# A change to a kernel

A Trainium2 kernel in raw Bass. Each change is traced through the code before it is run; then its result is given, and at the end why.

## The inputs

From the reference program:

~~~python
kernel_name = 'mk_flamingo_gated_d2_seqx_r8_9c915e'
~~~

The reference program's inputs, by name, type and shape:

~~~text
x: float32 [16, 64, 512]
ctx_4096: float32 [16, 64, 512]
mask_BxSxS2_ff1: float32 [16, 64, 64]
g_xattn: float32 [2]
g_ffn: float32 [2]
L0_xattn_Wq: float32 [64, 64]
L0_xattn_bq: float32 [64]
L0_xattn_Wk: float32 [64, 64]
L0_xattn_bk: float32 [64]
L0_xattn_Wv: float32 [64, 64]
L0_xattn_bv: float32 [64]
L0_xattn_Wo: float32 [64, 64]
L0_xattn_bo: float32 [64]
L0_ffn_gate: float32 [8, 16]
L0_ffn_kernel: float32 [512, 512]
L0_ffn_bias: float32 [512]
L0_ffn_lora_A: float32 [16, 32, 512]
L0_ffn_lora_B: float32 [16, 512, 32]
L0_ffn_lora_A_shared: float32 [32, 512]
L0_ffn_lora_B_shared: float32 [512, 32]
L1_xattn_wq: float32 [512, 4096]
L1_xattn_wk: float32 [512, 1024]
L1_xattn_wv: float32 [512, 1024]
L1_xattn_wo: float32 [4096, 512]
L1_ffn_router_w: float32 [4, 512]
L1_ffn_A: float32 [4, 16, 512]
L1_ffn_B: float32 [4, 512, 16]
~~~

## The kernel

This version passes the check below. Parts that the changes do not touch are left out, as marked.

~~~python
from contextlib import ExitStack
import numpy as np
import concourse.bass as bass
from concourse import mybir
F32 = mybir.dt.float32
F32R = mybir.dt.float32r
ALU = mybir.AluOpType
ACT = mybir.ActivationFunctionType
AX_X = mybir.AxisListType.X
P = 128
BATCH, SEQ, D = 16, 64, 512
PAIRS = BATCH * SEQ // P
# ... lines 13 to 24 stand in the diff
HALF = P // RANK
GROUPS, GH, DK = 8, 4, 128
MASKED = -1e9
HUGE = 3e38
EXPERTS, ERANK = 4, 16
MID = EXPERTS * ERANK
LORA_SCALE = 4.0
ds = bass.ds
def after(eng, sem, value):
    if not isinstance(value, int) or value > 0:
        eng.wait_ge(sem, value)
def three_passes(pe, out, weights, moving, k_steps, part=None):
    last = None
    for k in part or range(k_steps):
        wh, wl = weights(k)
        mh, ml = moving(k)
        for n, (w, m) in enumerate(((wl, mh), (wh, ml), (wh, mh))):
            last = pe.matmul(out, w, m, start=(k == 0 and n == 0), stop=(k == k_steps - 1 and n == 2))
    return last
class Pool:
    def __init__(self, nc, ctx, stage):
        self.nc, self.ctx, self.stage = nc, ctx, stage
    def sb(self, name, shape, dt=F32):
        return self.ctx.enter_context(self.nc.sbuf_tensor(f"{self.stage}_{name}", shape, dt))
    def ps(self, name, shape):
        return self.ctx.enter_context(self.nc.psum_tensor(f"{self.stage}_{name}", shape, F32))
    def sem(self, name):
        return self.ctx.enter_context(self.nc.semaphore(f"{self.stage}_{name}"))
class RowNorm:
# ... lines 54 to 59 left out
    def moments_of(self, dve, src, turn):
# ... lines 61 to 68 left out
        dve.tensor_scalar(self.moments[:, 1:2], self.moments[:, 1:2], EPS, None, ALU.add).then_inc(self.steps, 1)
# ... lines 70 to 72 left out
    def root(self, pool, turn):
        pool.wait_ge(self.steps, self.STEPS * turn + 5)
        pool.tensor_tensor(self.rstd[:], self.moments[:, 1:2], self.power[:], ALU.pow).then_inc(self.rooted, 1)
    def apply(self, dve, out, src, turn):
        dve.wait_ge(self.rooted, turn + 2)
        dve.tensor_scalar(out, src, self.moments[:, 0:1], self.rstd[:], ALU.subtract, ALU.mult)\
           .then_inc(self.applied, 1)
def tile_of(x, t):
    return x[:, ds(t, 1), :].rearrange("p o d -> p (o d)")
def layer_0_attention(nc, a, x_all, ident, gates, k_dram, v_dram, ffn):
    with ExitStack() as ctx:
        al = Pool(nc, ctx, "a")
        ctx_t = al.sb("ctx_t", [P, 2, D])
        big = ffn.lora[:].rearrange("p (k h) n -> p k (h n)", k=KT)
        ctxTh = al.sb("ctxTh", [P, KT, PAIRS * P], F32R)
        ctxTl = al.sb("ctxTl", [P, KT, PAIRS * P], F32R)
        wvh = al.sb("wvh", [P, KT, GROUPS * DK], F32R)
# ... lines 90 to 134 stand in the diff
                eng.tensor_tensor(ctxTl[:, k], big[:, k], ctxTh[:, k].bitcast(F32), ALU.subtract).then_inc(done, 1)
        wk_view = a["wk"].rearrange("(k p) n -> p k n", p=P)
        x_view = a["x"].rearrange("(t p) d -> p t d", p=P)
        ctx_view = a["ctx"].rearrange("(t p) d -> p t d", p=P)
        block = ctx.enter_context(nc.Block())
        @block.sync
        def _(sp):
            def load_wk(g):
                after(sp, s["wlo"], g)
                sp.dma_start(land[:], wk_view[:, :, ds(g * DK, DK)]).then_inc(s["wk_in"], 16)
            def load_ctx(p):
                if not isinstance(p, int) or p >= 2:
                    sp.wait_ge(s["l0v"], p - 1)
# ... lines 148 to 150 left out
            def store(g):
# ... lines 152 to 154 left out
                sp.wait_ge(s["v1_ev"], g + 1)
                sp.dma_start(v_dram[:, :, ds(g, 1), :].rearrange("g p o n -> p g (o n)"),
                             vrow[:].rearrange("p h n -> p (h n)").rearrange("p (g n) -> p g n", n=DK))\
                  .then_inc(s["v_st"], 16)
            sp.dma_start(x_all[:, 0], x_view[:, 0]).then_inc(s["x0_in"], 16)
# ... lines 160 to 163 left out
            sp.dma_start(x_all[:, 1], x_view[:, 1]).then_inc(s["x1_in"], 16)
            for k in range(KT):
                sp.wait_ge(s["ctx_lo_a" if k < KT // 2 else "ctx_lo_b"], k % (KT // 2) + 1)
                sp.dma_start(big[:, k], a["wv"][k * P:k * P + P, :]).then_inc(wv_in[k], 16)
            sp.dma_start(x_all[:, 2:], x_view[:, 2:]).then_inc(s["x_in"], 16)
# ... lines 169 to 171 left out
            sp.wait_ge(s["wv_lo"], KT)
# ... lines 173 to 179 left out
            sp.wait_ge(s["k_st"], 16 * GROUPS)
            sp.wait_ge(s["v_st"], 16 * GROUPS)
        @block.scalar
        def _(act):
            act.wait_ge(s["zeroed"], 1)
# ... lines 185 to 191 stand in the diff
            def split_wk(g):
                act.wait_ge(s["wk_in"], 16 * g + 16)
                after(act, s["k1"], g)
                act.activation(wh[:], land[:], ACT.Copy).then_inc(s["whi"], 1)
            def take_tile(p):
                after(act, s["v1"], p)
# ... lines 198 to 256 stand in the diff
            act.wait_ge(s["ctx_lo_a"], KT // 2)
            act.wait_ge(s["ctx_lo_b"], KT // 2)
            take_tile(0)
            act.wait_ge(s["tab_in"], TABLES)
            act.activation(gates[:], gates[:], ACT.Tanh).then_inc(s["gate"], 1)
# ... lines 262 to 268 stand in the diff
            body(0, before=False)
# ... lines 270 to 280 stand in the diff
            pool.memset(kpad[:], 0.0).then_inc(s["zeroed"], 1)
# ... lines 282 to 287 stand in the diff
                pool.tensor_tensor(wl[:], land[:], wh[:].bitcast(F32), ALU.subtract).then_inc(s["wlo"], 1)
            def rotate_k(p, h):
                if isinstance(p, int) and p == 0 and h == 0:
                    pool.wait_ge(s["tab_in"], TABLES)
                pool.wait_ge(s["ksw"], 4 * p + 2 * h + 2)
                kv = ksw[:, h].rearrange("p (b q) -> p b q", q=SEQ)
                pool.tensor_tensor(kv, kv, sink[:].rearrange("p (o q) -> p o q", o=1)
                                   .broadcast_to([P, D // SEQ, SEQ]), ALU.mult).then_inc(s["kt2"], 1)
                pool.wait_ge(s["kt2"], 2 * p + h + 1)
                pool.wait_ge(s["kcos"], 2 * p + h + 1)
                pool.tensor_tensor(krot[:, h], krot[:, h], ksw[:, h], ALU.add).then_inc(s["kready"], 1)
            def x_update(p):
# ... lines 300 to 325 stand in the diff
            body(0, before=False)
            with pool.Fori(1, PAIRS - 1) as p:
                body(p)
            body(PAIRS - 1, more=False)
            x_update(PAIRS - 1)
        @block.vector
        def _(dve):
            def k_cos(p, h):
# ... lines 334 to 503 stand in the diff
        self.lora = al.sb("lora", [P, 2 * LORA_CHUNKS, D])
        self.lora_a, self.lora_b = self.lora[:, 0:LORA_CHUNKS], self.lora[:, LORA_CHUNKS:]
        self.a_all = al.sb("a_all", [P, KT, PAIRS, 2 * RANK])
        self.gcol = al.sb("gcol", [P, LORA_CHUNKS, PAIRS])
# ... lines 508 to 511 left out
    def mix_gates(self, dve):
        dve.wait_ge(self.loaded, 16 * self.LOADS)
        for c in range(LORA_CHUNKS):
            dve.tensor_tensor(self.mix[:, c], self.gcol[:, c].rearrange("p (b o) -> p b o", o=1)
                              .broadcast_to([P, PAIRS, RANK]),
                              self.eye_r[:].rearrange("p (o r) -> p o r", o=1).broadcast_to([P, PAIRS, RANK]),
                              ALU.mult).then_inc(self.mixed, 1)
    def effective_a(self, pe, bank, k):
        if k == 0:
            pe.wait_ge(self.mixed, LORA_CHUNKS)
        after(pe, self.a_ev, max(k - 1, 0))
        for c in range(LORA_CHUNKS):
            last = pe.matmul(bank, self.lora_a[:, c, k * P:k * P + P], self.mix[:, c].rearrange("p b r -> p (b r)"),
                             start=(c == 0), stop=(c == LORA_CHUNKS - 1))
        last.then_inc(self.a, 1)
# ... lines 527 to 537 left out
def layer_0_ffn(nc, a, x_all, ident, gates, xTh, xTl, ffn, att):
    with ExitStack() as ctx:
        al = Pool(nc, ctx, "f")
# ... lines 541 to 544 left out
        xn, xn2 = al.sb("xn", [P, D]), al.sb("xn2", [P, D])
# ... lines 546 to 653 left out
        def _(pe):
            def effective_b(h):
                for c in range(LORA_CHUNKS):
                    last = pe.matmul(out_ps[:, h], mix[:, c, h * HALF:h * HALF + HALF].rearrange("p b r -> p (b r)"),
                                     lora_b[:, c], start=(c == 0), stop=(c == LORA_CHUNKS - 1))
                last.then_inc(s["eff"], 1)
            def transpose(p):
                pe.wait_ge(norm1.applied, p + 1)
                after(pe, s["t1_ev"], p)
                for k in range(KT):
                    last = pe.transpose(t1_ps[:, k], xn[:, k * P:k * P + P], ident[:])
                last.then_inc(s["t1"], 1)
# ... lines 666 to 728 left out
        self.xn = al.sb("xn", [P, 2, D])
        self.xnT = al.sb("xnT", [P, 2, KT, P])
        self.mid = al.sb("mid", [P, PAIRS, MID + EXPERTS])
        self.norm = RowNorm(al, "norm")
# ... lines 733 to 736 left out
        for half in (slice(0, MID), slice(MID, 2 * MID)):
# ... lines 738 to 748 left out
    def apply(self, dve, x_all, t):
        after(dve, self.t, t - 1)
        self.norm.apply(dve, self.xn[:, t % 2], x_all[:, t], t)
    def transpose(self, pe, ident, t_ps, t):
        if 0 <= t < PAIRS:
            pe.wait_ge(self.norm.applied, t + 1)
            after(pe, self.t_ev, t)
            for k in range(KT):
                last = pe.transpose(t_ps[:, k], self.xn[:, t % 2, k * P:k * P + P], ident[:])
            last.then_inc(self.t, 1)
# ... lines 759 to 782 left out
        self.kT = al.sb("kT", [P, PAIRS * P])
        self.vr = al.sb("vr", [P, PAIRS, DK])
        self.s = {n: al.sem(n) for n in ("tab_in", "mask_in", "wq_in", "wo_in", "k_in", "v_in", "wq_hi", "wq_lo", "q")}
# ... lines 786 to 810 left out
        h, half = i % GH, i // GH
# ... lines 812 to 818 left out
    def wq_low(self, pool, g, part=None):
# ... lines 820 to 823 left out
def layer_1_attention(nc, a, x_all, gates, ident, xTh, xTl, att, experts):
    with ExitStack() as ctx:
        al = Pool(nc, ctx, "g")
        cosq, sinq, cap, wqh, wql = att.cosq, att.sinq, att.cap, att.wqh, att.wql
        wo_land, kT, vr = att.wo_land, att.kT, att.vr
        woh, wol = al.sb("woh", [P, GH, D], F32R), al.sb("wol", [P, GH, D], F32R)
        qT = al.sb("qT", [P, BATCH, GH, SEQ])
        qcos, qsw = al.sb("qcos", [P, 2, D]), al.sb("qsw", [P, 2, D])
        S = al.sb("S", [P, PAIRS, 2, P])
        smax, ssum, srec = (al.sb(n, [P, PAIRS, 4]) for n in ("smax", "ssum", "srec"))
        PT = al.sb("PT", [P, PAIRS, 2 * P])
        oh, ol = al.sb("oh", [P, 2, GH, 2, SEQ], F32R), al.sb("ol", [P, 2, GH, 2, SEQ], F32R)
        a_ps = att.a_ps
        s_ps = [al.ps("s_ps0", [P, D]), al.ps("s_ps1", [P, D])]
        o_ps = [al.ps(f"o_ps{b}", [P, GH, SEQ]) for b in range(2)]
# ... lines 839 to 852 left out
        def bank(kind, i, first=False):
# ... lines 854 to 889 left out
            def exp(g, c):
                act.wait_ge(s["sub"], CH * g + c + 1)
                t = S[:, 2 * c:2 * c + 2]
                act.activation(t, t, ACT.Exp).then_inc(s["expd"], 1)
# ... lines 894 to 991 left out
        def _(dve):
# ... lines 993 to 1006 left out
            def rotate(g, i):
# ... lines 1008 to 1012 left out
                h, half = i % GH, i // GH
                dve.tensor_tensor(qT[:, half * 8:half * 8 + 8, h, :], qcos[:, i % 2].rearrange(per_seq, q=SEQ),
                                  qsw[:, i % 2].rearrange(per_seq, q=SEQ), ALU.add).then_inc(s["qrot"], 1)
            def rows(t, c):
                return t[:, 2 * c:2 * c + 2].rearrange("p t n -> p (t n)").rearrange("p (n o) -> p n o", o=1)\
                    .broadcast_to([P, 8, SEQ])
            def chunk(c):
                return S[:, 2 * c:2 * c + 2].rearrange("p t h n -> p (t h n)").rearrange("p (n k) -> p n k", k=SEQ)
            def stat(t, c):
                return t[:, 2 * c:2 * c + 2].rearrange("p t n -> p (t n)")
            def group(g, q=True):
                def limit(c):
                    dve.wait_ge(s["score"], CH * g + c + 1)
                    for t in range(2):
                        last = dve.tensor_tensor(
# ... lines 1028 to 1031 left out
                def less_max(c):
                    dve.wait_ge(s["cap"], CH * g + c + 1)
                    dve.tensor_reduce(stat(smax, c), chunk(c), AX_X, ALU.max).then_inc(s["mx"], 1)
                    dve.wait_ge(s["mx"], CH * g + c + 1)
                    dve.tensor_tensor(chunk(c), chunk(c), rows(smax, c), ALU.subtract).then_inc(s["sub"], 1)
                def normalise(c):
                    dve.wait_ge(s["expd"], CH * g + c + 1)
                    dve.tensor_reduce(stat(ssum, c), chunk(c), AX_X, ALU.add).then_inc(s["ssum"], 1)
                    dve.wait_ge(s["ssum"], CH * g + c + 1)
                    dve.reciprocal(stat(srec, c), stat(ssum, c)).then_inc(s["srec"], 1)
                    dve.wait_ge(s["srec"], CH * g + c + 1)
                    dve.tensor_tensor(chunk(c), chunk(c), rows(srec, c), ALU.mult).then_inc(s["norm"], 1)
# ... lines 1044 to 1048 left out
                def add(g, t):
# ... lines 1050 to 1114 left out
        def _(pe):
# ... lines 1116 to 1129 left out
            def project_q(g, i, first=False):
                if i == 0:
                    pe.wait_ge(s["wq_lo"], KT * g + KT)
                if not first:
                    wait_bank(g - 1, "q", i)
                elif i >= 2:
                    pe.wait_ge(s["qcos"], i - 1)
                att.q_tile(pe, bank("q", i, first)[:], i, xTh, xTl)
            def group(g, q=True):
                pe.wait_ge(s["k_in"], 16 * g + 16)
                for c in range(CH):
                    if c % 2 == 0:
                        pe.wait_ge(s["qrot"], QT * g + GH * (1 + c // 2))
                    if c < 2:
                        after(pe, s["pt"], PAIRS * g)
                    else:
                        pe.wait_ge(s["cap"], CH * g + c - 1)
                    for t in range(2):
                        for h in range(2):
# ... lines 1149 to 1157 stand in the diff
                    after(pe, s["olo"], 2 * (PAIRS * g + t))
                    for b in range(2):
                        r = slice(b * SEQ, b * SEQ + SEQ)
                        last = pe.matmul(o_ps[b][:].rearrange("p h q -> p (h q)"), vr[r, t, :], PT[r, t, :],
                                         start=True, stop=True)
                    last.then_inc(s["av"], 1)
                parts = (wqh, wql) if not q else (woh, wol)
                def project_out(g, t, kind="out", parts=(woh, wol)):
# ... lines 1166 to 1172 left out
                def transpose(t):
                    pe.wait_ge(s["norm"], CH * g + t // 2 + 1)
                    if t >= 2:
                        pe.wait_ge(s["pt"], PAIRS * g + t - 1)
                    for h in range(2):
                        last = pe.transpose(s_ps[t % 2][:, h * P:h * P + P], S[:, t, h], ident[:])
                    last.then_inc(s["t"], 1)
# ... lines 1180 to 1213 left out
def layer_1_ffn(nc, a, x_all, ident, gates, experts, out):
    with ExitStack() as ctx:
        al = Pool(nc, ctx, "h")
# ... lines 1217 to 1249 left out
        def _(dve):
# ... lines 1251 to 1281 left out
            def low(t):
                dve.wait_ge(s["m_hi"], t + 1)
                rows = parts[MID:, t % 2]
# ... lines 1285 to 1298 left out
        def _(pe):
# ... lines 1300 to 1305 left out
            for t in range(PAIRS):
                pe.wait_ge(s["weighed"], t + 1)
                after(pe, s["m_lo"], t - 1)
                pe.transpose(t_ps[t % 2][:], weighed[:, t].rearrange("p c m -> p (c m)"), ident[:]).then_inc(s["mt"], 1)
# ... lines 1310 to 1312 left out
def flamingo_gated(nc, a, out):
    k_dram = nc.dram_tensor("k_scratch", (GROUPS, P, PAIRS * P), F32, kind="Internal").ap()
    v_dram = nc.dram_tensor("v_scratch", (GROUPS, P, PAIRS, DK), F32, kind="Internal").ap()
    with ExitStack() as ctx:
        al = Pool(nc, ctx, "all")
        x_all = al.sb("x_all", [P, PAIRS, D])
        ident = al.sb("ident", [P, P])
        gates = al.sb("gates", [P, 4])
        ffn = FfnInputs(Pool(nc, ctx, "ffn"))
        layer_0_attention(nc, a, x_all, ident, gates, k_dram, v_dram, ffn)
        al = Pool(nc, ctx, "att")
        xTh = al.sb("xTh", [P, KT, PAIRS * P], F32R)
        xTl = al.sb("xTl", [P, KT, PAIRS * P], F32R)
        att = AttentionInputs(al, k_dram, v_dram)
        layer_0_ffn(nc, a, x_all, ident, gates, xTh, xTl, ffn, att)
        experts = Experts(Pool(nc, ctx, "exp"))
        layer_1_attention(nc, a, x_all, gates, ident, xTh, xTl, att, experts)
        layer_1_ffn(nc, a, x_all, ident, gates, experts, out)
def rotary_tables(scale):
    freq = 1.0 / np.float32(10000.0) ** (np.arange(0, DK, 2, dtype=np.float32) / np.float32(DK))
    angle = (np.arange(SEQ, dtype=np.float32)[:, None] * freq[None, :]).T.astype(np.float64)
    cos, sin = np.cos(angle) * scale, np.sin(angle) * scale
# ... lines 1335 to 1344 stand in the diff
    lower = np.arange(EXPERTS)[None, :] < np.arange(EXPERTS)[:, None]
    c["first"] = np.tile(lower.astype(np.float32).reshape(1, -1), (P, 1))
    return c
def kernel(**inputs):
    import concourse.bacc as bacc
    from concourse.bass_utils import run_bass_kernel_spmd
    i = {k: np.asarray(v) for k, v in inputs.items()}
    rows = BATCH * SEQ
    arrays = {
        "x": i["x"].reshape(rows, D),
        "ctx": i["ctx_4096"].reshape(rows, D),
# ... lines 1356 to 1380 left out
~~~

## The check

Each version is built for the chip and then run in the instruction-level simulator with its race detector on. The run must end, and the outputs must be finite and agree with the reference within bounds. A version can fail by a data race, a semaphore race, a deadlock, NaN or inf, wrong values, a read of memory that it has not written, or a refusal by the build. The simulator fills memory that was never written with NaN and refuses most reads of bytes that still belong to an earlier tile.

## Change 1, to the kernel above

~~~diff
--- before.py
+++ after.py
@@ -13,12 +13,15 @@
 KT = D // P
 EPS = 1e-5
 WIN, PAD, HD0 = 16, 8, 8
-ROWS0 = P // HD0
-PADDED = PAD + D + WIN - PAD - 1
-STRIP = 2 * ROWS0
+STRIP = 32
 STRIPS = P // STRIP
-BURSTS = WIN // STRIPS
-TAP_ORDER = [8 * half + 2 * strip + odd for half in range(2) for odd in range(2) for strip in range(STRIPS)]
+QUAD = STRIP // HD0
+STRETCH = 32
+STRETCHES = D // STRETCH
+PER_HALF = STRETCHES // 2
+SPAN = STRETCH + WIN - 1
+PITCH = 64
+PADDED = D - STRETCH + PITCH
 LORAS, RANK = 16, 32
 LORA_CHUNKS = LORAS * RANK // P
 INNER = 2 * RANK + 1
@@ -90,45 +93,44 @@
         wvl = al.sb("wvl", [P, KT, GROUPS * DK], F32R)
         w_diag = al.sb("w_diag", [P, 4, P])
         bias = al.sb("bias", [P, 4])
-        pick = al.sb("pick", [P, 2, STRIP])
+        head, qbias = al.sb("head", [P, QUAD]), al.sb("qbias", [P, QUAD])
+        band = al.sb("band", [P, SPAN])
         cosk, sink = al.sb("cosk", [P, SEQ]), al.sb("sink", [P, SEQ])
         gbo = al.sb("gbo", [P, 1])
         xn = al.sb("xn", [P, D])
         norm = RowNorm(al, "norm")
+        qx = al.sb("qx", [P, STRETCHES, QUAD, STRETCH])
         kpad, vpad = al.sb("kpad", [P, PADDED]), al.sb("vpad", [P, PADDED])
-        prod = al.sb("prod", [P, 2 * STRIPS, D])
-        sT = al.sb("sT", [P, 2, D])
-        probs = al.sb("probs", [P, 4, WIN, ROWS0])
-        smax, ssum, srec = (al.sb(n, [P, 4, ROWS0]) for n in ("smax", "ssum", "srec"))
-        rep = al.sb("rep", [P, 4, 4, P])
-        ev = al.sb("ev", [P, 4, D])
-        evs = al.sb("evs", [P, 4, D])
-        evq = al.sb("evq", [P, 2, D])
+        S = al.sb("S", [P, 2, STRIPS, PER_HALF, PITCH])
+        smax, ssum, srec = (al.sb(n, [P, STRIPS * PER_HALF]) for n in ("smax", "ssum", "srec"))
+        PT = al.sb("PT", [P, PER_HALF // 2, STRIPS, P])
+        vT = al.sb("vT", [P, 2, PER_HALF // 2, P])
+        att = al.sb("att", [P, 2, 2, PER_HALF // 2, STRETCH])
         otmp = al.sb("otmp", [P, D])
         land = al.sb("land", [P, KT, DK])
         wh, wl = al.sb("wh", [P, KT, DK], F32R), al.sb("wl", [P, KT, DK], F32R)
         tokh, tokl = al.sb("tokh", [P, KT, P], F32R), al.sb("tokl", [P, KT, P], F32R)
         ksw, krot = al.sb("ksw", [P, 2, D]), al.sb("krot", [P, 2, D])
         vrow = al.sb("vrow", [P, 2, D])
-        q_ps, k_ps = al.ps("q_ps", [P, D]), al.ps("k_ps", [P, D])
-        s_ps = al.ps("s_ps", [P, 2, D])
-        e_ps = [al.ps("e_ps0", [P, D]), al.ps("e_ps1", [P, D])]
-        e_ps = [s_ps[:, 0], s_ps[:, 1], e_ps[0][:], e_ps[1][:]]
+        s_ps = al.ps("s_ps", [P, STRIPS, D])
+        o_ps = al.ps("o_ps", [P, 2, D])
         kv_ps = [al.ps("kv_ps0", [P, D]), al.ps("kv_ps1", [P, D])]
         eff_ps = [bank[:, 0:PAIRS * RANK] for bank in kv_ps]
-        po = k_ps
+        q_ps, k_ps, v_ps = o_ps[:, 1], o_ps[:, 0], o_ps[:, 0]
         s = {n: al.sem(n) for n in (
             "x0_in", "x1_in", "x_in", "ctx_in", "small_in", "wk_in", "zeroed", "tab_in", "gate", "ctx_hi", "ctx_lo_a", "ctx_lo_b",
-            "wv_hi", "wv_lo",
-            "l0q", "l0k", "l0v", "k_ev", "v_ev", "prod", "score", "sT_ev", "sc", "mx", "sub", "expd",
-            "ssum", "srec", "norm", "rep", "e", "ev", "pair", "quad", "pick_in", "osum", "o_ev", "x_add",
+            "wv_hi", "wv_lo", "mask_in", "qbias",
+            "l0q", "l0k", "l0v", "q_ev", "k_ev", "v_ev", "score", "limited", "mx", "sub", "expd",
+            "ssum", "srec", "norm", "pt", "pt_ev", "vt", "vt_ev", "pv", "part", "att", "osum", "o_ev", "x_add",
             "whi", "wlo", "tok", "k0", "k1", "v0", "v1", "ksw", "kcos", "kt2", "kready", "v0_ev", "v1_ev",
             "k_st", "v_st")}
         ctxT_in = [al.sem(f"ctxT_in{k}") for k in range(KT)]
         wv_in = [al.sem(f"wv_in{k}") for k in range(KT)]
         SMALL = 16 * 4
         TABLES = 16 * 4
-        QUADS = WIN // 4
+        BANKS = PER_HALF // 2
+        def first_of(b):
+            return b // 2 * 4 + b % 2
         def ctx_low(eng, chunks, done):
             for k in chunks:
                 eng.wait_ge(s["ctx_hi"], k + 1)
@@ -185,7 +187,8 @@
             for h in (0, 64):
                 act.dma_start(w_diag[h:h + 64, :, h:h + 64], a["W4"].rearrange("c (n o) -> c n o", n=4)).then_inc(s["small_in"], 16)
                 act.dma_start(bias[h:h + 64, :], a["b4"]).then_inc(s["small_in"], 16)
-            act.dma_start(pick[:].rearrange("p o c -> p (o c)"), a["pick"]).then_inc(s["pick_in"], 16)
+            act.dma_start(head[:], a["head"]).then_inc(s["mask_in"], 16)
+            act.dma_start(band[:], a["band"]).then_inc(s["mask_in"], 16)
             for tensor, view in ((ident[:], a["ident"]), (cosk[:], a["cosk"]), (sink[:], a["sink"]),
                                  (gates[:], a["g4"].partition_broadcast(P))):
                 act.dma_start(tensor, view).then_inc(s["tab_in"], 16)
@@ -198,59 +201,78 @@
                 cols = ds(p * P, P)
                 act.activation(tokh[:], ctxTh[:, :, cols].bitcast(F32), ACT.Copy)
                 act.activation(tokl[:], ctxTl[:, :, cols].bitcast(F32), ACT.Copy).then_inc(s["tok"], 1)
+            def q_evacuate(p):
+                act.wait_ge(s["l0q"], p + 1)
+                for h in range(QUAD):
+                    last = act.activation(qx[:, :, h], q_ps.rearrange("p (i t) -> p i t", t=STRETCH), ACT.Identity,
+                                          bias=qbias[:, h:h + 1], scale=head[:, h:h + 1])
+                last.then_inc(s["q_ev"], 1)
             def k_evacuate(p):
                 act.wait_ge(s["l0k"], p + 1)
-                after(act, s["prod"], WIN * p)
-                act.activation(kpad[:, PAD:PAD + D], k_ps[:], ACT.Identity, bias=bias[:, 1:2]).then_inc(s["k_ev"], 1)
-            def out_evacuate(p):
-                act.wait_ge(s["osum"], QUADS * p + QUADS)
+                act.activation(kpad[:, PAD:PAD + D], k_ps, ACT.Identity, bias=bias[:, 1:2]).then_inc(s["k_ev"], 1)
+            def v_evacuate(p):
+                act.wait_ge(s["l0v"], p + 1)
+                after(act, s["vt"], 2 * p)
+                act.activation(vpad[:, PAD:PAD + D], v_ps, ACT.Identity, bias=bias[:, 2:3]).then_inc(s["v_ev"], 1)
+            def out_evacuate(p, bank):
+                act.wait_ge(s["osum"], p + 1)
                 after(act, s["x_add"], p)
-                act.activation(otmp[:], po[:], ACT.Identity, bias=gbo[:], scale=gates[:, 0:1]).then_inc(s["o_ev"], 1)
+                act.activation(otmp[:], bank, ACT.Identity, bias=gbo[:], scale=gates[:, 0:1]).then_inc(s["o_ev"], 1)
+            def exp(p, h):
+                act.wait_ge(s["sub"], 2 * p + h + 1)
+                taps = S[:, h, :, :, 0:SPAN].rearrange("p g i k -> p (g i) k")
+                act.activation(taps, taps, ACT.Exp, scale=float(HD0) ** -0.5).then_inc(s["expd"], 1)
+            def keep_turned(p, h):
+                for b in range(BANKS):
+                    act.wait_ge(s["pt"], BANKS * (2 * p + h) + b + 1)
+                    act.activation(PT[:, b].rearrange("p g n -> p (g n)"), s_ps[:, b], ACT.Copy).then_inc(s["pt_ev"], 1)
+            def keep_values(p, h):
+                act.wait_ge(s["vt"], 2 * p + h + 1)
+                act.activation(vT[:, h].rearrange("p i n -> p (i n)"), o_ps[:, 1], ACT.Copy).then_inc(s["vt_ev"], 1)
             def swap_k(p, h):
                 act.wait_ge(s["kcos"], 2 * p + h + 1)
                 after(act, s["kready"], 2 * p)
-                act.activation(ksw[0:64, h], kv_ps[1 - h][64:128, :], ACT.Copy).then_inc(s["ksw"], 1)
-                act.activation(ksw[64:128, h], kv_ps[1 - h][0:64, :], ACT.Copy).then_inc(s["ksw"], 1)
-            def v_evacuate(p):
-                act.wait_ge(s["l0v"], p + 1)
-                after(act, s["ev"], WIN * p)
-                act.activation(vpad[:, PAD:PAD + D], kv_ps[0][:], ACT.Identity, bias=bias[:, 2:3]).then_inc(s["v_ev"], 1)
+                act.activation(ksw[0:64, h], kv_ps[h][64:128, :], ACT.Copy).then_inc(s["ksw"], 1)
+                act.activation(ksw[64:128, h], kv_ps[h][0:64, :], ACT.Copy).then_inc(s["ksw"], 1)
+            def row_evacuate(p, h):
+                act.wait_ge(s[f"v{h}"], p + 1)
+                if h == 0:
+                    after(act, s["v_st"], 16 * p)
+                act.activation(vrow[:, h], kv_ps[h][:], ACT.Copy).then_inc(s[f"v{h}_ev"], 1)
             def body(p, more=True, before=True):
                 if before:
-                    split_wk(p)
-                    v_evacuate(p)
-                for h in range(2):
-                    act.wait_ge(s["score"], BURSTS * p + 2 * h + 2)
-                    after(act, s["sc"], p)
-                    act.activation(sT[:, h], s_ps[:, h], ACT.Copy).then_inc(s["sT_ev"], 1)
-                    if h == 0:
-                        swap_k(p, 0)
+                    row_evacuate(p - 1, 1)
+                    take_tile(p)
+                v_evacuate(p)
                 if before:
-                    out_evacuate(p - 1)
-                act.wait_ge(s["sub"], p + 1)
-                act.activation(probs[:], probs[:], ACT.Exp, scale=float(HD0) ** -0.5).then_inc(s["expd"], 1)
+                    keep_turned(p - 1, 1)
+                exp(p, 0)
+                keep_values(p, 0)
+                swap_k(p, 0)
                 swap_k(p, 1)
-                act.wait_ge(s["v0"], p + 1)
-                after(act, s["v_st"], 16 * p)
-                act.activation(vrow[:, 0], kv_ps[1][:], ACT.Copy).then_inc(s["v0_ev"], 1)
-                act.wait_ge(s["norm"], p + 1)
-                for w in range(WIN):
-                    after(act, s["e"], WIN * p + max(w - 3, 0))
-                    act.activation(rep[:, w % 4].rearrange("p t (h c) -> p t h c", c=HD0),
-                                   probs[:, :, w, :].rearrange("p t (h o) -> p t h o", o=1)
-                                   .broadcast_to([P, 4, ROWS0, HD0]), ACT.Copy).then_inc(s["rep"], 1)
-                    if w == 2 and more:
-                        k_evacuate(p + 1)
-                    if w == 11:
-                        act.wait_ge(s["v1"], p + 1)
-                        act.activation(vrow[:, 1], kv_ps[0][:], ACT.Copy).then_inc(s["v1_ev"], 1)
-                    if w == 13 and more:
-                        take_tile(p + 1)
+                if more:
+                    split_wk(p + 1)
+                if before:
+                    out_evacuate(p - 1, o_ps[:, 0])
+                if more:
+                    q_evacuate(p + 1)
+                exp(p, 1)
+                keep_turned(p, 0)
+                if more:
+                    k_evacuate(p + 1)
+                keep_values(p, 1)
+                row_evacuate(p, 0)
             act.wait_ge(s["small_in"], SMALL)
+            act.wait_ge(s["mask_in"], 32)
+            for h in range(QUAD):
+                last = act.activation(qbias[:, h:h + 1], head[:, h:h + 1], ACT.Copy, scale=bias[:, 0:1])
+            last.then_inc(s["qbias"], 1)
+            act.wait_ge(s["qbias"], 1)
             for k in range(KT):
                 act.wait_ge(ctxT_in[k], 16)
                 act.activation(ctxTh[:, k], big[:, k], ACT.Copy).then_inc(s["ctx_hi"], 1)
                 if k == 1:
+                    q_evacuate(0)
                     act.wait_ge(s["zeroed"], 3)
                     k_evacuate(0)
             split_wk(0)
@@ -262,7 +284,6 @@
             act.wait_ge(s["gate"], 1)
             act.activation(gbo[:], bias[:, 3:4], ACT.Copy, scale=gates[:, 0:1]).then_inc(s["gate"], 1)
             act.wait_ge(s["gate"], 2)
-            v_evacuate(0)
             for k in range(KT):
                 act.wait_ge(wv_in[k], 16)
                 act.activation(wvh[:, k], big[:, k], ACT.Copy).then_inc(s["wv_hi"], 1)
@@ -270,11 +291,13 @@
             with act.Fori(1, PAIRS - 1) as p:
                 body(p)
             body(PAIRS - 1, more=False)
+            row_evacuate(PAIRS - 1, 1)
             ffn.keep_a(act, eff_ps[0], 0)
+            keep_turned(PAIRS - 1, 1)
             ffn.keep_a(act, eff_ps[1], 1)
-            out_evacuate(PAIRS - 1)
             ffn.keep_a(act, eff_ps[0], 2)
             ffn.keep_a(act, eff_ps[1], 3)
+            out_evacuate(PAIRS - 1, s_ps[:, 0])
         @block.gpsimd
         def _(pool):
             pool.memset(w_diag[:], 0.0).then_inc(s["zeroed"], 1)
@@ -282,6 +305,7 @@
             pool.memset(vpad[:], 0.0).then_inc(s["zeroed"], 1)
             norm.start(pool)
             norm.root(pool, 0)
+            pool.memset(S[:], 0.0).then_inc(s["zeroed"], 1)
             def split_wk(g):
                 pool.wait_ge(s["whi"], g + 1)
                 after(pool, s["k1"], g)
@@ -300,26 +324,17 @@
                 pool.wait_ge(s["o_ev"], p + 1)
                 xp = tile_of(x_all, p)
                 pool.tensor_tensor(xp, xp, otmp[:], ALU.add).then_inc(s["x_add"], 1)
-            def sum_two(p, j):
-                pool.wait_ge(s["ev"], WIN * p + 2 * j + 2)
-                after(pool, s["quad"], QUADS * p + max(j // 2 - 1, 0))
-                pool.tensor_tensor(evs[:, j % 4], ev[:, 2 * j % 4], ev[:, (2 * j + 1) % 4], ALU.add)\
-                    .then_inc(s["pair"], 1)
             def body(p, more=True, before=True):
-                if before:
-                    split_wk(p)
-                    sum_two(p - 1, WIN // 2 - 1)
-                    if more:
-                        norm.root(pool, p + 1)
+                if more:
+                    norm.root(pool, p + 1)
                 rotate_k(p, 0)
+                rotate_k(p, 1)
+                if more:
+                    split_wk(p + 1)
                 if before:
                     x_update(p - 1)
-                rotate_k(p, 1)
-                for j in range(WIN // 2 - 1 if more else WIN // 2):
-                    sum_two(p, j)
             ctx_low(pool, range(KT // 2, KT), s["ctx_lo_b"])
             split_wk(0)
-            norm.root(pool, 1)
             for k in range(KT):
                 pool.wait_ge(s["wv_hi"], k + 1)
                 pool.tensor_tensor(wvl[:, k], big[:, k], wvh[:, k].bitcast(F32), ALU.subtract).then_inc(s["wv_lo"], 1)
@@ -334,170 +349,206 @@
                 dve.wait_ge(s[f"k{h}"], p + 1)
                 after(dve, s["k_st"], 16 * p)
                 dve.tensor_tensor(krot[:, h].rearrange("p (b q) -> p b q", q=SEQ),
-                                  kv_ps[1 - h][:].rearrange("p (b q) -> p b q", q=SEQ),
+                                  kv_ps[h][:].rearrange("p (b q) -> p b q", q=SEQ),
                                   cosk[:].rearrange("p (o q) -> p o q", o=1).broadcast_to([P, D // SEQ, SEQ]),
                                   ALU.mult).then_inc(s["kcos"], 1)
-            def weigh_v(p, w):
-                dve.wait_ge(s["e"], WIN * p + w + 1)
-                if w % 2 == 0:
-                    after(dve, s["pair"], 8 * p + max(w // 2 - 1, 0))
-                dve.tensor_tensor(ev[:, w % 4], e_ps[w % 4], vpad[:, w:w + D], ALU.mult).then_inc(s["ev"], 1)
-            def sum_four(p, m):
-                dve.wait_ge(s["pair"], 8 * p + 2 * m + 2)
-                after(dve, s["osum"], QUADS * p + max(m - 1, 0))
-                dve.tensor_tensor(evq[:, m % 2], evs[:, 2 * m % 4], evs[:, (2 * m + 1) % 4], ALU.add)\
-                   .then_inc(s["quad"], 1)
+            def rows(stat):
+                return stat[:].rearrange("p (n o) -> p n o", o=1).broadcast_to([P, STRIPS * PER_HALF, SPAN])
+            def taps_of(h):
+                return S[:, h, :, :, 0:SPAN].rearrange("p g i k -> p (g i) k")
+            def less_max(p, h):
+                n = 2 * p + h
+                taps = taps_of(h)
+                dve.wait_ge(s["score"], n + 1)
+                dve.tensor_tensor(taps, s_ps[:].rearrange("p g (i k) -> p (g i) k", k=PITCH)[:, :, 0:SPAN],
+                                  band[:].rearrange("p (o k) -> p o k", o=1).broadcast_to([P, STRIPS * PER_HALF, SPAN]),
+                                  ALU.min).then_inc(s["limited"], 1)
+                dve.wait_ge(s["limited"], n + 1)
+                dve.tensor_reduce(smax[:], taps, AX_X, ALU.max).then_inc(s["mx"], 1)
+                dve.wait_ge(s["mx"], n + 1)
+                dve.tensor_tensor(taps, taps, rows(smax), ALU.subtract).then_inc(s["sub"], 1)
+            def normalise(p, h):
+                n = 2 * p + h
+                taps = taps_of(h)
+                dve.wait_ge(s["expd"], n + 1)
+                dve.tensor_reduce(ssum[:], taps, AX_X, ALU.add).then_inc(s["ssum"], 1)
+                dve.wait_ge(s["ssum"], n + 1)
+                dve.reciprocal(srec[:], ssum[:]).then_inc(s["srec"], 1)
+                dve.wait_ge(s["srec"], n + 1)
+                dve.tensor_tensor(taps, taps, rows(srec), ALU.mult).then_inc(s["norm"], 1)
+            def gather(p, h):
+                n = 2 * p + h
+                dve.wait_ge(s["pv"], n + 1)
+                out = att[:, h].rearrange("p e i t -> p (e i) t")
+                heads = o_ps[:].rearrange("p e (i h t) -> p (e i) h t", h=QUAD, t=STRETCH)
+                dve.tensor_scalar(out, heads[:, :, 0], head[:, 0:1], None, ALU.mult).then_inc(s["part"], 1)
+                for q in range(1, QUAD):
+                    dve.wait_ge(s["part"], (QUAD - 1) * n + q)
+                    dve.scalar_tensor_tensor(out, heads[:, :, q], head[:, q:q + 1], out, ALU.mult, ALU.add)\
+                       .then_inc(s["part" if q < QUAD - 1 else "att"], 1)
             def body(p, more=True, before=True):
-                dve.wait_ge(s["l0q"], p + 1)
-                dve.wait_ge(s["k_ev"], p + 1)
-                for n, w in enumerate(TAP_ORDER):
-                    if n % STRIPS == 0:
-                        after(dve, s["score"], BURSTS * p + n // STRIPS - 1)
-                    dve.scalar_tensor_tensor(prod[:, n % (2 * STRIPS)], q_ps[:], bias[:, 0:1], kpad[:, w:w + D],
-                                             ALU.add, ALU.mult).then_inc(s["prod"], 1)
-                    if n in (1, 3) and before:
-                        weigh_v(p - 1, WIN - 2 + n // 2)
-                    if n == 6 and before:
-                        sum_four(p - 1, QUADS - 1)
-                    if n == 4 and not more:
-                        ffn.mix_gates(dve)
-                    if n == 8 and more:
-                        norm.moments_of(dve, tile_of(x_all, p + 1), p + 1)
-                    if n == 12 and more:
-                        norm.apply(dve, xn[:], tile_of(x_all, p + 1), p + 1)
-                    if n == 10:
-                        if not before:
-                            dve.wait_ge(s["tab_in"], TABLES)
-                        k_cos(p, 0)
-                scores = s_ps[:].rearrange("p h n -> p (h n)").rearrange("p (t w r) -> p t w r", t=4, w=WIN)
-                dve.wait_ge(s["sc"], p + 1)
-                dve.tensor_reduce(smax[:], scores.rearrange("p t w r -> p t r w"), AX_X, ALU.max).then_inc(s["mx"], 1)
-                dve.wait_ge(s["mx"], p + 1)
-                after(dve, s["rep"], WIN * p)
-                def by_row(stat):
-                    return stat[:].rearrange("p t (o r) -> p t o r", o=1).broadcast_to([P, 4, WIN, ROWS0])
-                dve.tensor_tensor(probs[:], scores, by_row(smax), ALU.subtract).then_inc(s["sub"], 1)
+                if before:
+                    gather(p - 1, 0)
+                less_max(p, 0)
+                if not before:
+                    dve.wait_ge(s["tab_in"], TABLES)
+                if more:
+                    norm.moments_of(dve, tile_of(x_all, p + 1), p + 1)
+                k_cos(p, 0)
+                if more:
+                    dve.wait_ge(s["l0q"], p + 1)
+                    norm.apply(dve, xn[:], tile_of(x_all, p + 1), p + 1)
+                normalise(p, 0)
                 k_cos(p, 1)
-                dve.wait_ge(s["expd"], p + 1)
-                dve.tensor_reduce(ssum[:], probs[:].rearrange("p t w r -> p t r w"), AX_X, ALU.add).then_inc(s["ssum"], 1)
-                dve.wait_ge(s["ssum"], p + 1)
-                dve.reciprocal(srec[:], ssum[:]).then_inc(s["srec"], 1)
-                dve.wait_ge(s["srec"], p + 1)
-                dve.tensor_tensor(probs[:], probs[:], by_row(srec), ALU.mult).then_inc(s["norm"], 1)
-                dve.wait_ge(s["v_ev"], p + 1)
-                for w in range(WIN - 2 if more else WIN):
-                    weigh_v(p, w)
-                    if w in (6, 10, 13):
-                        sum_four(p, (w - 5) // 4)
+                if before:
+                    gather(p - 1, 1)
+                less_max(p, 1)
+                if not more:
+                    ffn.mix_gates(dve)
+                normalise(p, 1)
             dve.wait_ge(s["x0_in"], 16)
             norm.moments_of(dve, x_all[:, 0], 0)
             norm.apply(dve, xn[:], x_all[:, 0], 0)
             ctx_low(dve, range(KT // 2), s["ctx_lo_a"])
-            dve.wait_ge(s["small_in"], SMALL)
+            dve.wait_ge(s["mask_in"], 32)
+            dve.wait_ge(s["zeroed"], 4)
             dve.wait_ge(s["x1_in"], 16)
             body(0, before=False)
             dve.wait_ge(s["x_in"], 16)
             with dve.Fori(1, PAIRS - 1) as p:
                 body(p)
             body(PAIRS - 1, more=False)
-            sum_four(PAIRS - 1, QUADS - 1)
+            gather(PAIRS - 1, 0)
+            gather(PAIRS - 1, 1)
         @block.tensor
         def _(pe):
-            def k_proj(h):
-                return three_passes(pe, kv_ps[1 - h][:], lambda k: (wh[:, k], wl[:, k]),
-                                    lambda k: (ctxTh[:, k, h * D:h * D + D], ctxTl[:, k, h * D:h * D + D]), KT)
-            def v_proj(h, part=None):
-                return three_passes(pe, kv_ps[1 - h][:], lambda k: (tokh[:, k], tokl[:, k]),
+            FIRST, LAST = range(KT - 1), range(KT - 1, KT)
+            def k_proj(p, h, part=None):
+                return three_passes(pe, kv_ps[h][:], lambda k: (wh[:, k], wl[:, k]),
+                                    lambda k: (ctxTh[:, k, h * D:h * D + D], ctxTl[:, k, h * D:h * D + D]), KT, part)
+            def v_proj(p, h, part=None):
+                return three_passes(pe, kv_ps[h][:], lambda k: (tokh[:, k], tokl[:, k]),
                                     lambda k: (wvh[:, k, h * D:h * D + D], wvl[:, k, h * D:h * D + D]), KT, part)
-            def q_and_k(p):
+            def project_q(p):
                 pe.wait_ge(norm.applied, p + 1)
-                pe.matmul(q_ps[:], w_diag[:, 0], xn[:], start=True, stop=True).then_inc(s["l0q"], 1)
+                pe.matmul(q_ps, w_diag[:, 0], xn[:], start=True, stop=True).then_inc(s["l0q"], 1)
+            def project_k(p):
                 pe.wait_ge(s["ctx_in"], 16 * p + 16)
-                if not isinstance(p, int) or p >= 2:
-                    pe.wait_ge(s["o_ev"], p - 1)
-                pe.matmul(k_ps[:], w_diag[:, 1], tile_of(ctx_t, p % 2), start=True, stop=True).then_inc(s["l0k"], 1)
-            def out_sum(p, j):
-                pe.wait_ge(s["quad"], QUADS * p + j + 1)
-                pe.matmul(po[:], w_diag[:, 3], evq[:, j % 2], start=(j == 0), stop=(j == QUADS - 1))\
-                    .then_inc(s["osum"], 1)
+                pe.matmul(k_ps, w_diag[:, 1], tile_of(ctx_t, p % 2), start=True, stop=True).then_inc(s["l0k"], 1)
+            def project_v(p):
+                pe.matmul(v_ps, w_diag[:, 2], tile_of(ctx_t, p % 2), start=True, stop=True).then_inc(s["l0v"], 1)
+            def project_out(p, bank):
+                pe.wait_ge(s["att"], 2 * p + 2)
+                for h in range(2):
+                    last = pe.matmul(bank[:, h * (D // 2):(h + 1) * (D // 2)], w_diag[:, 3],
+                                     att[:, h].rearrange("p e (n c) t -> p n e (c t)", c=2), start=True, stop=True)
+                last.then_inc(s["osum"], 1)
+            def score(p, h):
+                for slot in range(PER_HALF):
+                    n = h * PER_HALF + first_of(slot // 2) + slot % 2 * 2
+                    for g in range(STRIPS):
+                        r = slice(g * STRIP, g * STRIP + STRIP)
+                        last = pe.matmul(s_ps[:, g, slot * PITCH:slot * PITCH + SPAN], qx[r, n].rearrange("p h t -> p (h t)"),
+                                         kpad[r, n * STRETCH:n * STRETCH + SPAN], start=True, stop=True)
+                last.then_inc(s["score"], 1)
+            def turn(p, h):
+                pe.wait_ge(s["norm"], 2 * p + h + 1)
+                for b in range(BANKS):
+                    for g in range(STRIPS):
+                        last = pe.transpose(s_ps[:, b, g * P:g * P + P],
+                                            S[:, h, g, 2 * b:2 * b + 2].rearrange("p i k -> p (i k)"), ident[:])
+                    last.then_inc(s["pt"], 1)
+            def turn_values(p, h):
+                for b in range(BANKS):
+                    n = (h * PER_HALF + first_of(b)) * STRETCH
+                    last = pe.transpose(o_ps[:, 1, b * P:b * P + P], vpad[:, n:n + P], ident[:])
+                last.then_inc(s["vt"], 1)
+            def turned(p, h, more=True):
+                pe.wait_ge(s["vt_ev"], 2 * p + h + (2 if more else 1))
+                pe.wait_ge(s["pt_ev"], BANKS * (2 * p + h) + BANKS)
+            def attend(p, h):
+                for b in range(BANKS):
+                    for g in range(STRIPS):
+                        c = slice(g * STRIP, g * STRIP + STRIP)
+                        for e in range(2):
+                            r = slice(e * PITCH, e * PITCH + SPAN)
+                            last = pe.matmul(o_ps[c, e, b * P:b * P + P], vT[r, h, b, c], PT[r, b, g], start=True, stop=True)
+                last.then_inc(s["pv"], 1)
             def body(p, more=True, before=True):
+                pe.wait_ge(s["q_ev"], p + 1)
+                pe.wait_ge(s["k_ev"], p + 1)
+                after(pe, s["pt_ev"], BANKS * (2 * p - 1))
+                score(p, 0)
+                after(pe, s["att"], 2 * p - 1)
+                project_v(p)
+                if not before:
+                    pe.wait_ge(s["ctx_lo_a"], KT // 2)
+                    pe.wait_ge(s["ctx_lo_b"], KT // 2)
+                pe.wait_ge(s["wlo"], p + 1)
+                after(pe, s["v0_ev"], p)
+                k_proj(p, 0).then_inc(s["k0"], 1)
+                pe.wait_ge(s["limited"], 2 * p + 1)
+                if before:
+                    turn(p - 1, 1)
+                else:
+                    pe.wait_ge(s["tab_in"], TABLES)
+                pe.wait_ge(s["v_ev"], p + 1)
+                turn_values(p, 0)
                 after(pe, s["v1_ev"], p)
-                pe.matmul(kv_ps[0][:], w_diag[:, 2], tile_of(ctx_t, p % 2), start=True, stop=True).then_inc(s["l0v"], 1)
+                k_proj(p, 1, FIRST)
                 if before:
-                    pe.wait_ge(s["ev"], WIN * p - 2)
+                    turned(p - 1, 1)
+                k_proj(p, 1, LAST).then_inc(s["k1"], 1)
                 if before:
-                    out_sum(p - 1, 2)
-                for burst in range(BURSTS):
-                    half, odd = divmod(burst, 2)
-                    pe.wait_ge(s["prod"], WIN * p + STRIPS * (burst + 1))
-                    for strip in range(STRIPS):
-                        last = pe.matmul(s_ps[strip * STRIP:strip * STRIP + STRIP, half], pick[:, odd],
-                                         prod[:, STRIPS * (burst % 2) + strip], start=(odd == 0), stop=(odd == 1))
-                    last.then_inc(s["score"], 1)
-                    if burst == (0 if before else 1):
-                        pe.wait_ge(s["wlo"], p + 1)
-                        after(pe, s["v0_ev"], p)
-                        if not before:
-                            pe.wait_ge(s["ctx_lo_a"], KT // 2)
-                            pe.wait_ge(s["ctx_lo_b"], KT // 2)
-                        k_proj(0).then_inc(s["k0"], 1)
-                    if burst == 1 and before:
-                        out_sum(p - 1, QUADS - 1)
-                    if burst == 2:
-                        pe.wait_ge(s["v_ev"], p + 1)
-                        k_proj(1).then_inc(s["k1"], 1)
+                    attend(p - 1, 1)
+                after(pe, s["pt_ev"], BANKS * (2 * p))
+                score(p, 1)
+                if before:
+                    pe.wait_ge(s["att"], 2 * p)
+                    project_out(p - 1, o_ps[:, 0])
+                pe.wait_ge(s["vt_ev"], 2 * p + 1)
+                if more:
+                    project_q(p + 1)
                 if not before:
-                    pe.wait_ge(s["tab_in"], TABLES)
-                pe.wait_ge(s["sT_ev"], 2 * p + 2)
-                for t in range(4):
-                    for h in range(2):
-                        c = (2 * (t % 2) + h) * P
-                        last = pe.transpose(s_ps[:, t // 2, c:c + P], sT[:, h, t * P:t * P + P], ident[:])
-                last.then_inc(s["sc"], 1)
+                    pe.wait_ge(s["wv_lo"], KT)
+                pe.wait_ge(s["tok"], p + 1)
+                pe.wait_ge(s["kcos"], 2 * p + 1)
                 pe.wait_ge(s["ksw"], 4 * p + 2)
-                pe.wait_ge(s["kcos"], 2 * p + 1)
-                pe.wait_ge(s["tok"], p + 1)
-                if isinstance(p, int) and p == 0:
-                    pe.wait_ge(s["wv_lo"], KT)
-                v_proj(0).then_inc(s["v0"], 1)
+                v_proj(p, 0).then_inc(s["v0"], 1)
+                pe.wait_ge(s["limited"], 2 * p + 2)
+                turn(p, 0)
+                if before:
+                    pe.wait_ge(s["o_ev"], p)
                 if more:
-                    q_and_k(p + 1)
+                    project_k(p + 1)
+                    pe.wait_ge(s["q_ev"], p + 2)
+                turn_values(p, 1)
+                pe.wait_ge(s["kcos"], 2 * p + 2)
                 pe.wait_ge(s["ksw"], 4 * p + 4)
-                pe.wait_ge(s["kcos"], 2 * p + 2)
-                v_proj(1, [0])
-                for w in range(WIN):
-                    pe.wait_ge(s["rep"], WIN * p + w + 1)
-                    after(pe, s["ev"], WIN * p + max(w - 3, 0))
-                    for t in range(4):
-                        last = pe.transpose(e_ps[w % 4][:, t * P:t * P + P], rep[:, w % 4, t], ident[:])
-                    last.then_inc(s["e"], 1)
-                    if w in (2, 5, 8):
-                        k = (w + 1) // 3
-                        last = v_proj(1, [k])
-                        if k == KT - 1:
-                            last.then_inc(s["v1"], 1)
-                    if w == 10:
-                        if more:
-                            pe.wait_ge(s["k_ev"], p + 2)
-                        elif before:
-                            pe.wait_ge(s["o_ev"], p)
-                        out_sum(p, 0)
-                    if w == 13:
-                        out_sum(p, 1)
+                v_proj(p, 1, FIRST)
+                turned(p, 0)
+                if more:
+                    pe.wait_ge(s["k_ev"], p + 2)
+                v_proj(p, 1, LAST).then_inc(s["v1"], 1)
+                attend(p, 0)
             pe.wait_ge(s["small_in"], SMALL)
-            q_and_k(0)
-            pe.wait_ge(s["pick_in"], 16)
+            project_q(0)
+            project_k(0)
             body(0, before=False)
             with pe.Fori(1, PAIRS - 1) as p:
                 body(p)
             body(PAIRS - 1, more=False)
+            pe.wait_ge(s["v0_ev"], PAIRS)
+            ffn.effective_a(pe, eff_ps[0], 0)
+            turn(PAIRS - 1, 1)
             pe.wait_ge(s["v1_ev"], PAIRS)
-            ffn.effective_a(pe, eff_ps[0], 0)
-            out_sum(PAIRS - 1, 2)
             ffn.effective_a(pe, eff_ps[1], 1)
-            out_sum(PAIRS - 1, QUADS - 1)
+            pe.wait_ge(s["att"], 2 * PAIRS - 1)
+            turned(PAIRS - 1, 1, more=False)
+            attend(PAIRS - 1, 1)
             ffn.effective_a(pe, eff_ps[0], 2)
             ffn.effective_a(pe, eff_ps[1], 3)
+            project_out(PAIRS - 1, s_ps[:, 0])
 class FfnInputs:
     LOADS = 5
     def __init__(self, al):
@@ -1149,9 +1200,10 @@
                             for b in range(2):
                                 n = 4 * c + 2 * t + b
                                 col = ((2 * t + h) * 2 + b) * SEQ
-                                last = pe.matmul(s_ps[c % 2][:, col:col + SEQ],
-                                                 qT[:, n, 2 * h:2 * h + 2, :].rearrange("p h q -> p (h q)"),
-                                                 kT[:, n * SEQ:n * SEQ + SEQ], start=True, stop=True)
+                                for side in range(2):
+                                    last = pe.matmul(s_ps[c % 2][side * SEQ:side * SEQ + SEQ, col:col + SEQ],
+                                                     qT[:, n, 2 * h + side, :], kT[:, n * SEQ:n * SEQ + SEQ],
+                                                     start=True, stop=True)
                     last.then_inc(s["score"], 1)
                 def attend(t):
                     pe.wait_ge(s["pt"], PAIRS * g + t + 1)
@@ -1335,10 +1387,9 @@
     return (np.concatenate([cos, cos]).astype(np.float32), np.concatenate([-sin, sin]).astype(np.float32))
 def constants():
     c = {"ident": np.eye(P, dtype=np.float32)}
-    pick = np.zeros((P, 2, STRIP), np.float32)
-    for odd in range(2):
-        pick[np.arange(P), odd, odd * ROWS0 + np.arange(P) // HD0] = 1.0
-    c["pick"] = pick.reshape(P, 2 * STRIP)
+    c["head"] = (np.arange(P)[:, None] % STRIP // HD0 == np.arange(QUAD)[None, :]).astype(np.float32)
+    tap = np.arange(SPAN)[None, :] - np.arange(P)[:, None] % STRETCH
+    c["band"] = np.where((tap >= 0) & (tap < WIN), HUGE, -HUGE).astype(np.float32)
     c["cosk"], c["sink"] = rotary_tables(1.0)
     c["cosq"], c["sinq"] = rotary_tables(float(DK) ** -0.5)
     c["eye_r"] = (np.arange(P)[:, None] % RANK == np.arange(RANK)[None, :]).astype(np.float32)
~~~

### Trace

1. The diff, in order.
- Constants: `STRIP` 32, `STRIPS` 4, `QUAD` 4, `STRETCHES` 16, `PER_HALF` 8, `SPAN` 47, `PITCH` 64, `PADDED` 544.
- Buffers: out go `pick, prod, sT, probs, rep, ev, evs, evq`. In come `head, qbias, band, qx, S, PT, vT, att`. PSUM becomes `s_ps` (4 banks), `o_ps` (2), `kv_ps` (2). `q_ps` is `o_ps[:, 1]`; `k_ps` and `v_ps` are `o_ps[:, 0]`. Semaphores are renamed.
- ACT: q, k, v and out evacuations, `exp`, `keep_turned`, `keep_values`, `swap_k`, `row_evacuate`, a new body and tail.
- Pool: memset of `S`, new body order, `norm.root` moved.
- DVE: `less_max`, `normalise`, `gather`. PE: `score`, `turn`, `turn_values`, `attend`, new projections.
- Layer 1: one score matmul becomes two with 64 output partitions. Host: `head` and `band` replace `pick`.

2. Space and indices. PSUM uses 4+2+2 = 8 banks. In SBUF, about 53 KiB per partition leave and under 40 KiB enter. `first_of` gives 0, 1, 4, 5, so the largest `vpad` read is (8+5)*32+128 = 544 = `PADDED`. The largest `kpad` read is 480+47 = 527. Both fit.

3. Is the arithmetic the same attention? Row (h, t) of a score has `kpad[n*32+k]`, and `band` keeps k in [t, t+16), the same taps as the removed `kpad[:, w:w + D]`. Masked entries become -3e38; subtracting a moderate maximum stays finite and exp gives 0. Slot 2b+e holds stretch `first_of(b)+2e`. `vT` rows 64e..64e+46 hold positions of that same stretch, because `turn_values` takes 128 consecutive columns. `project_out` reorders to n, e, c: 4n+2e+c, which is `first_of(b)+2e` with b = 2n+c. `qbias` is bias times head, so `qx` is (q+bias)*head. The values agree.

4. Operand legality. `score` uses K=32 at partitions 0/32/64/96, row tile g into bank g. `attend` uses K=47 at 0 or 64, row tile e into bank e, column tile c. The Trainium skill's PSUM page says that different row tiles may not write one bank at the same time, while different column tiles may. Each row tile has its own bank here. Every matmul in these banks has `start=True, stop=True`, so a cleared written-bit destroys no open sum. The split sums, `k_proj(p, 1, FIRST)` then `LAST` and the `v_proj` pair, use `kv_ps[1]`, which nothing else writes between. `project_out` has a moving operand with free dims 2, 2, 64 against a flat 256-column output: the counts match, but no printed line shows the builder taking that form, so some doubt stays.

5. Who writes first? `S` columns 47..63 are read by `turn`. `pool.memset(S[:], 0.0)` is the fourth `zeroed`, and DVE waits 4 before touching `S`; PE reads after `norm`. `vpad` and `kpad` margins: ACT waits `zeroed` 3. `head` and `band`: two DMAs, `mask_in` 32, awaited by ACT and DVE. `ident` first serves `turn_values(0, 0)`, after `tab_in`. The host passing of the new constants sits in left-out lines.

6. `s_ps`, trip p=1. `score(1, 0)` waits `pt_ev` 4, which is `keep_turned(0, 0)` complete. `turn(0, 1)` waits `limited` 3, so DVE has read the scores. `score(1, 1)` waits `pt_ev` 8, the evacuation of `turn(0, 1)`. `turn(1, 0)` waits `limited` 4. For p=0, `score(0, 1)` follows `limited` 1. `keep_turned` reads bank b only after that bank's `pt`. Closed.

7. `o_ps`, trip p=1. `project_v(1)` needs `att` 1, so `gather(0, 0)` has left both banks. `turn_values(1, 0)` writes bank 1 after it. `attend(0, 1)` needs `v_ev` 2 for bank 0 and `vt_ev` 3 for bank 1. `project_out(0)` and `project_q(2)` follow `att` 2. `project_k(2)` needs `o_ev` 1. `turn_values(1, 1)` needs `q_ev` 3. `attend(1, 0)` needs `vt_ev` 4 and `k_ev` 3. On trip 7 without `more`, `vt_ev` 15 and `o_ev` 7 still free the banks. On trip 0, `project_v(0)` follows `k_ev` 1 and `project_k(1)` follows `v_ev` 1.

8. `kv_ps`. `k_proj(p, 0)` waits `v0_ev` p; `v_proj(p, 0)` waits `kcos` 2p+1 and `ksw` 4p+2. Half 1 has `v1_ev` p, `kcos` 2p+2 and `ksw` 4p+4. `swap_k` waits `kcos`, so ACT and DVE do not share the bank at once.

9. SBUF reuse. `qx` is rewritten after `l0q` p+2; `project_q(p+1)` follows `score(p, 1)`, and the TensorE page says MATMULs complete in program order. `kpad` is likewise closed by `l0k`, and `vpad` by `after(act, s["vt"], 2 * p)`. `PT` is rewritten only after `pt` of a `turn` issued behind the previous `attend`. `vT[:, h]` follows from `vt`. `att[:, 0]` is rewritten after `pv` of `attend(p, 0)`, which is behind `project_out(p-1)`. `xn` has the `l0q` p+1 wait. `less_max(p, 0)` overwrites `S[:, 0]` after `score`, which PE issues after `turn(p-1, 0)`. `srec` is reused behind waits on later DVE completions, and that queue is strict FIFO.

10. Counts. `part` gains 3 per gather, waits are 3n+1..3n+3, and the fourth step increments `att`. `pt` gains 4 per half, `vt` 1, `osum` 1 per pair. `ksw` gains 2 per half. All match.

11. Is there a wait cycle at p=1? DVE: gather (0,0), `less_max(1, 0)`, `k_cos`, apply(2), `normalise(1, 0)`, `k_cos(1, 1)`, gather (0,1). `k1` needs `turned(0, 1)`: `vt_ev` 3 and `pt_ev` 8. ACT produces both, through `keep_turned(0, 1)` and `keep_values(1, 0)`, before its first `swap_k`. `exp(1, 0)` also precedes them and depends only on `sub` 3. ACT's `split_wk(2)` waits `k1` 2, already reachable. `q_evacuate(2)` waits `project_q(2)`, which waits apply(2), whose root Pool issues first in its body. `exp(1, 1)` needs `score(1, 1)`, before `project_q` on PE. No cycle in the printed queues.

12. Start and tail. Pool's `root(1)` now follows the `wv_lo` loop; ACT finishes `wv_hi` before `body(0)`, so DVE's apply(1) is only delayed. At the end, `turned(7, 1, more=False)` asks `vt_ev` 16 and `pt_ev` 64, both reached. ACT's order `keep_a` 0, `keep_turned(7, 1)`, `keep_a` 1 matches PE's order. `project_out(7)` uses `s_ps[:, 0]`, emptied by `pt_ev` 64.

13. The sync queue loop (lines 173 to 179) is left out. ACT now wants `wk_in` for p+1 before it makes `v1_ev` p+1, so `load_wk(p+1)` must precede `store(p)` there. The printed lines do not settle it.

14. Layer 1. Each `side` writes 64 partitions from one head's `qT`, K=128, so the row tile is the full array; rows side*64+q are the old layout.

15. Weighing: no printed fault. The riskiest access is `attend(p - 1, 1)` into both `o_ps` banks, closed by `turned` and by `pe.wait_ge(s["v_ev"], p + 1)`. The remaining doubts are the hidden sync order and the shape in `project_out`. The forecast is a pass.

Verdict before the run: it passes the check (chance of passing: 77 in 100).

### Result

The version passed the check. It also gave the right result on a Trainium2 chip.

## Why change 1 passed

A near version failed with a data race:

~~~text
PsumBankConflict: PSUM bank conflict (core 0): PE WRITE(a_o_ps) and the earlier Activation READ(a_o_ps) both use PSUM bank 5, partitions 0-31, and nothing orders them: the earlier instruction is Activation instruction #51 and engine PE is only synchronized with Activation instructions through #50.
Prior Instruction I-225 : ACT Activation wait:S[a_vt]>=2 out=[dt.float32@a_vT_set+512:[[1024, 128], [1, 512]]] in=[dt.float32@a_o_ps_set+512:[[1024, 128], [1, 512]], 0, 1, 0] func=ActivationFunctionType.Copy  update:S[a_vt_ev]++1
[cut]
~~~

From that version to this one (the hunks that bear on the fault; 4 others are left out):

~~~diff
--- before.py
+++ after.py
@@ -472,9 +464,9 @@
                     last = pe.transpose(o_ps[:, 1, b * P:b * P + P], vpad[:, n:n + P], ident[:])
                 last.then_inc(s["vt"], 1)
+            def turned(p, h, more=True):
+                pe.wait_ge(s["vt_ev"], 2 * p + h + (2 if more else 1))
+                pe.wait_ge(s["pt_ev"], BANKS * (2 * p + h) + BANKS)
             def attend(p, h):
-                n = 2 * p + h
-                pe.wait_ge(s["vt_ev"], n + 1)
                 for b in range(BANKS):
-                    pe.wait_ge(s["pt_ev"], BANKS * n + b + 1)
                     for g in range(STRIPS):
                         c = slice(g * STRIP, g * STRIP + STRIP)
@@ -501,5 +495,9 @@
                 pe.wait_ge(s["v_ev"], p + 1)
                 turn_values(p, 0)
-                k_proj(p, 1)
+                after(pe, s["v1_ev"], p)
+                k_proj(p, 1, FIRST)
+                if before:
+                    turned(p - 1, 1)
+                k_proj(p, 1, LAST).then_inc(s["k1"], 1)
                 if before:
                     attend(p - 1, 1)
@@ -523,7 +524,11 @@
                     pe.wait_ge(s["q_ev"], p + 2)
                 turn_values(p, 1)
-                v_proj(p, 1)
+                pe.wait_ge(s["kcos"], 2 * p + 2)
+                pe.wait_ge(s["ksw"], 4 * p + 4)
+                v_proj(p, 1, FIRST)
+                turned(p, 0)
                 if more:
                     pe.wait_ge(s["k_ev"], p + 2)
+                v_proj(p, 1, LAST).then_inc(s["v1"], 1)
                 attend(p, 0)
             pe.wait_ge(s["small_in"], SMALL)
~~~

The place that could break is `attend(p, 0)`. It writes both banks of `o_ps`, and shortly before it `turn_values(p, 1)` has filled `o_ps[:, 1]` for ACT's `keep_values(p, 1)` to copy out. PE must wait for that copy, not for the older one that supplies `vT[:, 0]`. `turned(p, 0)` waits `vt_ev` 2p+2, the later copy.

The near version waited inside `attend` for `n + 1`, which is 2p+1: enough for its operand, not for the bank. The message shows an ACT Copy with `wait:S[a_vt]>=2` reading `a_o_ps`, which is `keep_values(0, 1)`. The PE instruction is not named; likely it is `attend(0, 0)`, first strip, e = 1, hence bank 5, partitions 0-31. PE was synchronized through #50, likely `k_evacuate(1)`, which `pe.wait_ge(s["k_ev"], p + 2)` covers and which ACT issues just before #51.

The sibling `attend(p - 1, 1)` follows `turn_values(p, 0)` and had the same gap, waiting 2p where `turned(p - 1, 1)` waits 2p+1; the message does not report that one. The deciding rule, in the Trainium skill's PSUM page and in the message, is that two engines on one bank and quadrant must be ordered.

The trace in hindsight. The forecast was right. Step 7 decided it: recounted, `turned(0, 1)` asks `vt_ev` 3 and `turned(1, 0)` asks 4, each covering the newest copy out of `o_ps[:, 1]`. One detail of step 11 is off: ACT issues `keep_turned(0, 1)` before `exp(1, 0)`, so of the two only `keep_values(1, 0)` follows it; the finding of no cycle is unaffected. Step 15 named `attend(p - 1, 1)`; the reported run likely met the twin `attend(p, 0)`, which step 7 had also closed. Steps 5 and 13 rested on left-out lines, the host passing of the constants and the sync loop. The pass settles these and step 4's doubt that the builder takes the split `project_out` operand.

To carry over. When a PSUM bank is reused for another purpose, check that the writer waits for the latest reader of that bank, not merely for the copy that supplies its own operand.
